# A change to a kernel

A Trainium2 kernel in Tile for eight cores. Each change is traced through the code before it is run; then its result is given, and at the end why.

## The inputs

From the reference program:

~~~python
kernel_name = 'mk_flamingo_gated_d1_seqx_r4_651730'
~~~

The reference program's inputs, by name, type and shape, before any split over the cores:

~~~text
x: bfloat16 [32, 128, 256]
ctx_1024: bfloat16 [32, 128, 256]
g_xattn: bfloat16 [1]
g_ffn: bfloat16 [1]
L0_xattn_wq_w: bfloat16 [256, 256]
L0_xattn_wq_b: bfloat16 [256]
L0_xattn_wk_w: bfloat16 [256, 256]
L0_xattn_wk_b: bfloat16 [256]
L0_xattn_wv_w: bfloat16 [256, 256]
L0_xattn_wv_b: bfloat16 [256]
L0_xattn_dense_w: bfloat16 [256, 256]
L0_xattn_dense_b: bfloat16 [256]
L0_ffn_router_w: bfloat16 [256, 14]
L0_ffn_w1: bfloat16 [14, 256, 512]
L0_ffn_b1: bfloat16 [14, 512]
L0_ffn_w2: bfloat16 [14, 512, 256]
L0_ffn_b2: bfloat16 [14, 256]
~~~

## The kernel

This version passes the check below. Parts that the changes do not touch are left out, as marked.

~~~python
import concourse.bass as bass
import concourse.tile as tile
from concourse import mybir
from concourse.libnrt import CoreAddress, get_dma_mask_from_physical, logical_to_physical_core_id
F32 = mybir.dt.float32
BF = mybir.dt.bfloat16
F16 = mybir.dt.float16
I32 = mybir.dt.int32
A = mybir.AluOpType
ACT = mybir.ActivationFunctionType
AX = mybir.AxisListType
ENG = mybir.EngineType
SH = ("core_a", "core_b", "hbm")
E_, C_ = 14, 32
NH = E_ * C_
NX = 4
def input_shard_spec():
    return {"x": (SH, None, None), "ctx_1024": (SH, None, None)}
def kernel(tc, ins, outs):
    nc = tc.nc
    with (
        tc.sbuf_pool(name="const", bufs=1) as cp,
        tc.sbuf_pool(name="work", bufs=2) as wp,
        tc.psum_pool(name="sm", bufs=4) as ps,
    ):
        mine = cp.tile([128, 4, 256], BF, name="mine")
        with tc.manual_schedule():
            compute(tc, ins, mine, cp, wp, ps)
        gather_out(tc, outs[0], mine, cp)
def gather_out(tc, out, mine, cp):
    nc = tc.nc
    every = cp.tile([128, 4, 8, 256], BF, name="every")
# ... lines 33 to 49 left out
def load_ids(nc, xidi, engine):
    return nc.values_load_multi_w_load_instructions(xidi[0:1, 0:NX], engines=[engine], min_val=0, max_val=E_ - 1, skip_runtime_bounds_check_because="a count of experts clamped to 13")[1]
def compute(tc, ins, mine, cp, wp, ps):
    nc = tc.nc
    V, S, T, G = nc.vector, nc.scalar, nc.tensor, nc.gpsimd
    xs = cp.tile([128, 4, 256], BF, name="xs")
    cs = cp.tile([128, 4, 256], BF, name="cs")
    wn = {nm: cp.tile([128, 2, 256], BF, name="wn_" + nm) for nm in ("wq", "wk", "wv", "dense")}
    def wload(eng, nm):
        eng.dma_start(out=wn[nm][:], in_=ins[f"L0_xattn_{nm}_w"][:, :].rearrange("(c p) i -> p c i", p=128))
    def bload(eng, dst, nm, b):
        eng.dma_start(out=dst[:, b : b + 2, :], in_=ins[nm][b : b + 2, :, :].rearrange("b p d -> p b d"))
    bcb = cp.tile([128, 2, 2], BF, name="bcb")
    rw = cp.tile([128, 2, E_], BF, name="rw")
    gg = cp.tile([128, 2], BF, name="gg")
    bdc = cp.tile([128, 2], BF, name="bdc")
    bdr = cp.tile([128, 256], BF, name="bdr")
    b1s = cp.tile([128, 512], BF, name="b1s")
    b2s = cp.tile([128, 256], BF, name="b2s")
    w1s = cp.tile([128, E_, 2, 512], BF, name="w1s")
    w2s = cp.tile([128, E_, 4, 256], BF, name="w2s")
    def load1(e):
        nc.sync.dma_start(out=w1s[:, e : e + 2], in_=ins["L0_ffn_w1"][e : e + 2].rearrange("e (k p) f -> p e k f", p=128))
    def load2(e):
        nc.sync.dma_start(out=w2s[:, e : e + 2], in_=ins["L0_ffn_w2"][e : e + 2].rearrange("e (k p) d -> p e k d", p=128))
# ... lines 75 to 101 left out
    xn = cp.tile([128, 4, 256], BF, name="xn")
    xnT = [cp.tile([128, 2, 256], BF, name="xnT%d" % h) for h in range(2)]
    xT = [cp.tile([128, 2, 256], BF, name="xT%d" % h) for h in range(2)]
    cT = [cp.tile([128, 2, 256], BF, name="cT%d" % h) for h in range(2)]
    mv = cp.tile([128, 4, 2], F32, name="mv")
    sts = cp.tile([128, 4, 6], F32, name="sts")
    rs1 = cp.tile([128, 4], F32, name="rs1")
    tg = cp.tile([128, 2], F32, name="tg")
    wT = {nm: cp.tile([128, 2, 256], BF, name="wT_" + nm) for nm in ("wk", "wv")}
    pm = cp.tile([128, 1], F32, name="pm")
    rwc = cp.tile([128, 2, E_], F32, name="rwc")
    rhl = cp.tile([128, 2, 2, E_], BF, name="rhl")
    KT = [cp.tile([128, 2, 256], BF, name="KT%d" % h) for h in range(2)]
    wqm = [cp.tile([128, 2, 2, 4, 2, 16], BF, name="wqm%d" % hh) for hh in range(2)]
    Qm = [[cp.tile([128, 2, 256], BF, name="Qm%d%d" % (h, hh)) for hh in range(2)] for h in range(2)]
    et = [cp.tile([128, 2, 16], F32, name="et%d" % h) for h in range(2)]
    Ve = [cp.tile([128, 2, 16, 17], BF, name="Ve%d" % h) for h in range(2)]
    x1 = cp.tile([128, 4, 256 + E_], F32, name="x1")
    OT = [cp.tile([128, 2, 128], BF, name="OT%d" % b) for b in range(4)]
    OH = cp.tile([128, 4, E_], BF, name="OH")
    lm = cp.tile([128, 4, E_], F32, name="lm")
    mx = cp.tile([128, 4], F32, name="mx")
    slot = cp.tile([128, 4], F32, name="slot")
    hN = cp.tile([128, 4, 256], BF, name="hN")
    mv2 = cp.tile([128, 4, 2], F32, name="mv2")
    st2 = cp.tile([128, 4, 6], F32, name="st2")
    rs2 = cp.tile([128, 4], F32, name="rs2")
    wt_ = cp.tile([128, 4], F32, name="wt_")
    nmr = cp.tile([128, 4], F32, name="nmr")
    P = cp.tile([128, 4, NH + 128], BF, name="P")
    wdr = cp.tile([128, 2, 256 + E_], BF, name="wdr")
    e0t = cp.tile([128, 1], BF, name="e0t")
    bdt = cp.tile([128, 2], BF, name="bdt")
    pes, rps, ops, dps, ons, otps, kps, qps, vps = {}, {}, {}, {}, {}, {}, {}, {}, {}
    ones = cp.tile([128, 512], BF, name="ones")
    V.memset(ones[:, 0:128], 1.0)
    V.memset(ones[:, 128:512], 1.0)
    eps = cp.tile([128, 1], F32, name="eps")
    V.memset(eps[:], 1e-5)
    nmean = cp.tile([128, 128], BF, name="nmean")
# ... lines 142 to 148 left out
    ident = cp.tile([128, 128], BF, name="ident")
    G.affine_select(out=ident[:], in_=ones[:, 0:128], pattern=[[1, 128]], compare_op=A.is_equal, fill=0.0, base=0, channel_multiplier=-1)
# ... lines 151 to 153 left out
    warm = pb.tile([128, 512], F32, name="warm", tag="big")
    for i in range(5):
        T.matmul(warm[:], lhsT=ones[:, 0:128], rhs=ones[:], start=True, stop=True)
    pi = cp.tile([128, 1], I32, name="pi")
    pim = cp.tile([128, 2], I32, name="pim")
    G.iota(pi[:], pattern=[[0, 1]], base=0, channel_multiplier=1)
    hsel = cp.tile([128, 8], BF, name="hsel")
    G.affine_select(out=hsel[:], in_=ones[:, 0:8], pattern=[[-16, 8]], compare_op=A.is_ge, fill=0.0, base=0, channel_multiplier=1)
    G.affine_select(out=hsel[:], in_=hsel[:], pattern=[[16, 8]], compare_op=A.is_ge, fill=0.0, base=15, channel_multiplier=-1)
    bqh = cp.tile([128, 2, 16], BF, name="bqh")
    G.memset(bqh[:], 0.0)
    ustr = cp.tile([128, 128], BF, name="ustr")
    G.affine_select(out=ustr[:], in_=ones[:, 0:128], pattern=[[1, 128]], compare_op=A.is_gt, fill=0.0, base=0, channel_multiplier=-1)
    tri = cp.tile([128, 128], BF, name="tri")
    G.affine_select(out=tri[:], in_=ones[:, 0:128], pattern=[[1, 128]], compare_op=A.is_ge, fill=0.0, base=0, channel_multiplier=-1)
    crow = cp.tile([128, 256 + E_], BF, name="crow")
    G.memset(crow[:], 0.0)
    e0 = cp.tile([128, 1], BF, name="e0")
    G.memset(e0[:], 0.0)
    G.memset(e0[0:1, :], 1.0)
    base = cp.tile([128, E_], BF, name="base")
    G.memset(base[:], 0.0)
    G.iota(base[0:1, :], pattern=[[256, E_]], base=-6144, channel_multiplier=0, allow_small_or_imprecise_dtypes=True)
    big = cp.tile([128, 128], BF, name="big")
    G.tensor_scalar(out=big[:], in0=ident[:], scalar1=4096.0, scalar2=None, op0=A.mult)
    iot = cp.tile([128, E_, C_], F16, name="iot")
    G.iota(iot[:], pattern=[[256, E_], [1, C_]], base=-2048, channel_multiplier=0, allow_small_or_imprecise_dtypes=True)
    EI = cp.tile([128, E_, C_], BF, name="EI")
    iop = cp.tile([128, 3], F32, name="iop")
    kv = cp.tile([128, NX, E_], F32, name="kv")
    ev = cp.tile([128, NX, E_], F32, name="ev")
    rv = cp.tile([128, NX, C_], F32, name="rv")
    k32 = cp.tile([128, NX], F32, name="k32")
    RB = cp.tile([128, 2, 2, 128], F16, name="RB")
    ovc = cp.tile([128, 4], F32, name="ovc")
    ovb = cp.tile([128, 2], BF, name="ovb")
    identh = cp.tile([128, 128], F16, name="identh")
    thr = cp.tile([128, 15], F32, name="thr")
    U2 = cp.tile([128, 3, E_], BF, name="U2")
    E3 = cp.tile([128, 2, 128], BF, name="E3")
    w1x = cp.tile([128, NX, 2, 512], BF, name="w1x")
    w2x = cp.tile([128, NX, 4, 256], BF, name="w2x")
    def moe_consts():
        G.memset(EI[:], 1.0)
        for q in range(4):
            G.affine_select(out=EI[32 * q : 32 * q + 32], in_=EI[32 * q : 32 * q + 32], pattern=[[1, E_], [0, C_]], compare_op=A.is_equal, fill=0.0, base=0, channel_multiplier=-1)
        G.tensor_copy(identh[:], ident[:])
        G.tensor_copy(E3[:, :, 0:64], EI[:, 12:14, :].rearrange("p e c -> p (e c)").unsqueeze(1).to_broadcast([128, 2, 64]))
    moe_consts()
    for c in range(2):
        G.tensor_tensor(out=bqh[:, c, 8 * c : 8 * c + 8], in0=hsel[:], in1=bcb[:, 0, c : c + 1].to_broadcast([128, 8]), op=A.mult)
    G.iota(thr[:], pattern=[[C_, 15]], base=0, channel_multiplier=0, allow_small_or_imprecise_dtypes=True)
    for i, op in enumerate((A.is_gt, A.is_ge, A.is_equal)):
        G.affine_select(out=U2[:, i], in_=ones[:, 0:E_], pattern=[[1, E_]], compare_op=op, fill=0.0, base=0, channel_multiplier=-1)
# ... lines 208 to 215 left out
    def transp(src, b):
        pt = ps.tile([128, 2, 256], BF, name="pt_in", tag="sm")
        for j in range(2):
            for c in range(2):
                T.transpose(pt[:, c, j * 128 : j * 128 + 128], src[:, b + j, c * 128 : c * 128 + 128], ident[:])
        return pt
    def wtransp(w):
        pt = ps.tile([128, 2, 256], BF, name="pt_w", tag="sm")
        for ic in range(2):
            for oc in range(2):
                T.transpose(pt[:, ic, oc * 128 : oc * 128 + 128], w[:, oc, ic * 128 : ic * 128 + 128], ident[:])
        return pt
    def stats(b):
        V.bn_stats(sts[:, b, :], xs[:, b, :])
    def aggr(b):
        V.bn_aggr(mv[:, b, :], sts[:, b, :])
    def norm1(b):
        V.tensor_scalar(out=xn[:, b, :], in0=xs[:, b, :], scalar1=mv[:, b, 0:1], scalar2=rs1[:, b : b + 1], op0=A.subtract, op1=A.mult)
    def rstd1(b):
        S.activation(rs1[:, b : b + 2], mv[:, b : b + 2, 1], ACT.Ln, bias=eps[:])
        S.activation(rs1[:, b : b + 2], rs1[:, b : b + 2], ACT.Exp, scale=-0.5)
    def project(nm, src, h, dst):
        dst[h] = ps.tile([128, 2, 256], F32, name=nm, tag="sm")
        for c in range(2):
            for ic in range(2):
                T.matmul(dst[h][:, c, :], lhsT=wT[nm][:, ic, c * 128 : c * 128 + 128], rhs=src[h][:, ic, :], start=c == 0 and ic == 0, stop=c == 1 and ic == 1)
    def queries(h):
        qps[h] = [ps.tile([128, 2, 256], F32, name="qp", tag="sm") for _ in range(2)]
        for hh in range(2):
            for c in range(2):
                for ic in range(2):
                    T.matmul(qps[h][hh][:, c, :], lhsT=wqm[hh][:, ic, c].rearrange("p g a d -> p (g a d)"), rhs=xnT[h][:, ic, :], start=c == 0 and ic == 0, stop=c == 1 and ic == 1)
    def values(h):
        vps[h] = ps.tile([128, 2, 256], F32, name="vp", tag="sm")
        for j in range(2):
            b = 2 * h + j
            for ic in range(2):
                T.matmul(vps[h][:, j, :], lhsT=cT[h][:, ic, j * 128 : j * 128 + 128], rhs=wT["wv"][:, ic, :], start=j == 0 and ic == 0, stop=j == 1 and ic == 1)
    tps = {}
    def key_factor(h):
        tps[h] = ps.tile([128, 2, 16], F32, name="tp", tag="sm")
        for j in range(2):
            b = 2 * h + j
            for c in range(2):
                T.matmul(tps[h][:, j, :], lhsT=KT[h][:, c, j * 128 : j * 128 + 128], rhs=bqh[:, c, :], start=j == 0 and c == 0, stop=j == 1 and c == 1)
    def key_exp(h):
        S.activation(et[h][:], tps[h][:], ACT.Exp, scale=0.25)
    def vext(h):
        V.tensor_tensor(out=Ve[h][:, :, :, 0:16], in0=vps[h][:].rearrange("p j (h d) -> p j h d", h=16), in1=et[h][:].unsqueeze(3).to_broadcast([128, 2, 16, 16]), op=A.mult)
        V.tensor_copy(Ve[h][:, :, :, 16], et[h][:])
    def scores(i):
        b, half = divmod(i, 2)
        sp = pb.tile([128, 2, 4, 128], F32, name="sp", tag="big")
# ... lines 269 to 279 left out
        pe = wp.tile([128, 8, 128], BF, name="pe", bufs=6)
# ... lines 281 to 284 left out
    def mask(i):
        V.tensor_tensor(out=pes[i][:], in0=pes[i][:], in1=tri[:].unsqueeze(1).to_broadcast([128, 8, 128]), op=A.mult)
    def pv(i):
        b, half = divmod(i, 2)
        if half == 0:
            ops[b] = ps.tile([128, 16, 17], F32, name="op_", tag="sm")
        pe = pes[i]
        for j in range(2):
            for c in range(2):
                for hh in range(2):
                    h = c * 8 + (2 * half + j) * 2 + hh
                    T.matmul(ops[b][:, h, :], lhsT=pe[:, j * 4 + c * 2 + hh, :], rhs=Ve[b // 2][:, b % 2, h, :], start=True, stop=True)
    rcs = cp.tile([128, 4, 16], F32, name="rcs")
    def denom(b):
        V.reciprocal(rcs[:, b, :], ops[b][:, :, 16])
    def heads_scale(b):
        On = wp.tile([128, 16, 16], BF, name="On")
        V.tensor_tensor(out=On[:], in0=ops[b][:, :, 0:16], in1=rcs[:, b, :].unsqueeze(2).to_broadcast([128, 16, 16]), op=A.mult)
        ons[b] = On
    def heads_out(b):
        denom(b)
        heads_scale(b)
    def heads_T(b):
        otp = ps.tile([128, 2, 128], BF, name="otp", tag="sm")
        Onf = ons[b][:].rearrange("p h d -> p (h d)")
        for c in range(2):
            T.transpose(otp[:, c, :], Onf[:, c * 128 : c * 128 + 128], ident[:])
        otps[b] = otp
    def heads_evac(b):
        S.copy(OT[b][:], otps[b][:]) if b > 0 else V.tensor_copy(OT[b][:], otps[b][:])
    def dense_pre(b):
        dp = ps.tile([128, 256 + E_], F32, name="dp", tag="sm") if b == 0 else ps2.tile([128, 256 + E_], F32, name="dp", tag="sm2")
        dps[b] = dp
        T.matmul(dp[:], lhsT=ones[:, 0:128], rhs=crow[:], start=True, stop=False)
        T.matmul(dp[:, 0:256], lhsT=ident[:], rhs=xs[:, b, :], start=False, stop=False)
        for c in range(2):
            T.matmul(dp[:, 256:], lhsT=xT[b // 2][:, c, 128 * (b % 2) : 128 * (b % 2) + 128], rhs=rhl[:, 0, c, :], start=False, stop=False)
            T.matmul(dp[:, 256:], lhsT=xT[b // 2][:, c, 128 * (b % 2) : 128 * (b % 2) + 128], rhs=rhl[:, 1, c, :], start=False, stop=False)
    def dense(b):
        dp = dps[b]
        for c in range(2):
            T.matmul(dp[:], lhsT=OT[b][:, c, :], rhs=wdr[:, c, :], start=False, stop=c == 1)
    def top1(b):
        V.reduce_max(mx[:, b : b + 1], dps[b][:, 256:], axis=AX.X)
    def onehot(b):
        V.tensor_scalar(out=OH[:, b, :], in0=dps[b][:, 256:], scalar1=mx[:, b : b + 1], scalar2=None, op0=A.is_equal)
    def stats2(b):
        V.bn_stats(st2[:, b, :], dps[b][:, 0:256])
    def aggr2(b):
        V.bn_aggr(mv2[:, b, :], st2[:, b, :])
    def rstd2(b, n=1):
        S.activation(rs2[:, b : b + n], mv2[:, b : b + n, 1], ACT.Ln, bias=eps[:])
        S.activation(rs2[:, b : b + n], rs2[:, b : b + n], ACT.Exp, scale=-0.5)
    def nmr2(b):
        G.tensor_scalar(out=nmr[:, b : b + 1], in0=mv2[:, b, 0:1], scalar1=rs2[:, b : b + 1], scalar2=-1.0, op0=A.mult, op1=A.mult)
    def norm2(b, eng):
        if eng is S:
            S.activation(hN[:, b, :], x1[:, b, 0:256], ACT.Identity, scale=rs2[:, b : b + 1], bias=nmr[:, b : b + 1])
        else:
            eng.tensor_scalar(out=hN[:, b, :], in0=x1[:, b, 0:256], scalar1=mv2[:, b, 0:1], scalar2=rs2[:, b : b + 1], op0=A.subtract, op1=A.mult)
    def keep(b):
        S.copy(x1[:, b, :], dps[b][:])
    def rank(b):
        rp = ps2.tile([128, E_], F32, name="rp", tag="rp", bufs=1) if b < 3 else ps2.tile([128, E_], F32, name="rp", tag="sm2", bufs=3)
        T.matmul(rp[:], lhsT=ones[:, 0:128], rhs=base[:], start=True, stop=False)
        if b % 2:
            T.matmul(rp[:], lhsT=ones[:, 0:128], rhs=OH[:, b - 1, :], start=False, stop=False)
        T.matmul(rp[:], lhsT=big[:], rhs=OH[:, b, :], start=False, stop=False)
        T.matmul(rp[:], lhsT=ustr[:], rhs=OH[:, b, :], start=False, stop=True)
        rps[b] = rp
    def slots(b):
        V.reduce_max(slot[:, b : b + 1], rps[b][:], axis=AX.X)
    def place(b, eng):
        eng.tensor_scalar(out=P[:, b, 0:NH], in0=iot[:].rearrange("p e c -> p (e c)"), scalar1=slot[:, b : b + 1], scalar2=None, op0=A.is_equal)
    sbc = cp.tile([128, 512], F16, name="sbc")
    Xg = cp.tile([128, 2, 2, 512], BF, name="Xg")
    def gps2():
        return [ps.tile([128, NH], F32, name="gp", tag="sm") for _ in range(2)]
    def warm_up(t, n):
        T.matmul(t[:, 0:n], lhsT=ones[:, 0:128], rhs=ones[:, 0:n], start=True, stop=True)
    def gather(gps, b):
        for c in range(2):
            T.matmul(gps[c][:], lhsT=hN[:, b, c * 128 : c * 128 + 128], rhs=P[:, b, 0:NH], start=b % 2 == 0, stop=b % 2 == 1)
    def spill_counts(cn):
        for h in range(2):
            for b in (2 * h, 2 * h + 1):
                T.matmul(cn[0:E_, h : h + 1], lhsT=OH[:, b, :], rhs=ones[:, 0:1], start=b == 0, stop=b == 3)
    def spill_blocks(cn):
        V.tensor_scalar(out=ovc[0:E_, 0:2], in0=cn[0:E_, 0:2], scalar1=float(C_), scalar2=0.0, op0=A.subtract, op1=A.max)
        V.tensor_tensor(out=ovc[0:E_, 2:3], in0=ovc[0:E_, 0:1], in1=ovc[0:E_, 1:2], op=A.add)
        tj = wp.tile([128, 15], F32, name="tj")
        V.tensor_scalar(out=tj[0:E_, :], in0=thr[0:E_, :], scalar1=ovc[0:E_, 2:3], scalar2=None, op0=A.is_lt, op1=A.add, accum_out=ovc[0:E_, 3:4])
        V.tensor_copy(ovb[0:E_, 1:2], ovc[0:E_, 0:1])
        V.tensor_copy(ovb[0:E_, 0:1], ovc[0:E_, 3:4])
    def spill_prefix(cxp):
        T.matmul(cxp[:, 0, :], lhsT=ovb[:, 0:1].to_broadcast([128, 128]), rhs=U2[:, 1, :], start=True, stop=False)
        T.matmul(cxp[:, 1, :], lhsT=ovb[:, 1:2].to_broadcast([128, 128]), rhs=U2[:, 2, :], start=False, stop=True)
    V.tensor_scalar(out=pim[:, 1:2], in0=pi[:], scalar1=31, scalar2=None, op0=A.bitwise_and)
    V.tensor_copy(pm[:], pim[:, 1:2])
    V.memset(ovb[:], 0.0)
    stats(0)
    stats(1)
    aggr(0)
    aggr(1)
    rstd1(0)
    stats(2)
    stats(3)
    ptk = wtransp(wn["wk"])
    S.copy(wT["wk"][:], ptk[:])
# ... lines 394 to 424 left out
    rsum = ps.tile([128, E_], F32, name="rsum", tag="sm")
    T.matmul(rsum[:], lhsT=nmean[:], rhs=rw[:, 0, :], start=True, stop=False)
    T.matmul(rsum[:], lhsT=nmean[:], rhs=rw[:, 1, :], start=False, stop=True)
    V.tensor_tensor(out=rwc[:], in0=rw[:], in1=rsum[:].unsqueeze(1).to_broadcast([128, 2, E_]), op=A.add)
    V.tensor_scalar(out=tg[:], in0=tg[:], scalar1=1.0, scalar2=None, op0=A.add)
    scores(2)
    S.copy(KT[1][:], kps[1][:])
# ... lines 432 to 436 left out
    vext(0)
    V.scalar_tensor_tensor(out=iop[:], in0=pm[:].to_broadcast([128, 3]), scalar=-7.0, in1=iop[:], op0=A.mult, op1=A.add)
    V.tensor_copy(rhl[:, 0], rwc[:])
    V.reciprocal(tg[:], tg[:])
    V.tensor_tensor(out=rhl[:, 1], in0=rwc[:], in1=rhl[:, 0], op=A.subtract)
    V.tensor_scalar(out=tg[:], in0=tg[:], scalar1=-2.0, scalar2=1.0, op0=A.mult, op1=A.add)
    V.tensor_scalar(out=e0t[:], in0=e0[:], scalar1=tg[:, 0:1], scalar2=None, op0=A.mult)
    V.tensor_scalar(out=bdt[:], in0=bdc[:], scalar1=tg[:, 0:1], scalar2=None, op0=A.mult)
    scores(4)
    key_factor(1)
    key_exp(1)
    ptd = wtransp(wn["dense"])
    V.tensor_scalar(out=wdr[:, :, 0:256], in0=ptd[:], scalar1=tg[:, 0:1], scalar2=None, op0=A.mult)
    values(1)
    pv(0)
    wrp = ps.tile([128, 2, E_], F32, name="wrp", tag="sm")
    for ic in range(2):
        for oc in range(2):
            T.matmul(wrp[:, ic, :], lhsT=wn["dense"][:, oc, ic * 128 : ic * 128 + 128], rhs=rhl[:, 0, oc, :], start=(ic == 0 and oc == 0), stop=(ic == 1 and oc == 1))
    V.tensor_scalar(out=wdr[:, :, 256:], in0=wrp[:], scalar1=tg[:, 0:1], scalar2=None, op0=A.mult)
    vext(1)
    scores(5)
# ... lines 459 to 461 left out
    crp = ps.tile([1, 256 + E_], F32, name="crp", tag="sm")
# ... lines 463 to 475 left out
    scores(7)
    pbc.__exit__(None, None, None)
    ps2c = tc.psum_pool(name="sm2", bufs=3)
    ps2 = ps2c.__enter__()
    pv(3)
    heads_out(1)
# ... lines 482 to 525 left out
    onehot(2)
    V.scalar_tensor_tensor(out=nmr[:, 1:2], in0=mv2[:, 1, 0:1], scalar=-1.0, in1=rs2[:, 1:2], op0=A.mult, op1=A.mult)
    onehot(3)
    norm2(1, S)
# ... lines 530 to 538 left out
    gather(gpa, 0)
    aggr2(2)
    aggr2(3)
    slots(2)
    slots(3)
    rstd2(2, 2)
    place(2, V)
    place(3, V)
    keep(3)
    gather(gpa, 1)
    S.copy(Xg[:, 0, 0, 0:NH], gpa[0][:])
    S.copy(Xg[:, 1, 0, 0:NH], gpa[1][:])
    G.tensor_tensor(out=lm[:], in0=x1[:, :, 256:], in1=mx[:].unsqueeze(2).to_broadcast([128, 4, E_]), op=A.subtract)
    G.tensor_tensor(out=lm[:], in0=lm[:], in1=rs2[:].unsqueeze(2).to_broadcast([128, 4, E_]), op=A.mult)
    okt = cp.tile([128, 256], BF, name="okt")
    for i, (t, lo, hi) in enumerate(((rcs[:].rearrange("p b h -> p (b h)"), 1e-25, 1e13), (et[0][:].rearrange("p b h -> p (b h)"), 1e-17, 1e17), (et[1][:].rearrange("p b h -> p (b h)"), 1e-17, 1e17))):
        n, o = (64, 0) if i == 0 else (32, 128 + 64 * (i - 1))
        G.tensor_scalar(out=okt[:, o : o + n], in0=t, scalar1=lo, scalar2=None, op0=A.is_ge)
        G.tensor_scalar(out=okt[:, o + n : o + 2 * n], in0=t, scalar1=hi, scalar2=None, op0=A.is_le)
    cn = ps2.tile([128, 64], F32, name="cn", tag="rp", bufs=1)
    cxp = cn[:, 8 : 8 + 2 * E_].rearrange("p (i e) -> p i e", i=2)
    spill_counts(cn)
    norm2(2, V)
    norm2(3, V)
    S.activation(lm[:], lm[:], ACT.Exp)
    S.preload_act_table_set("gelu_and_others")
    spill_blocks(cn)
    sloth = cp.tile([128, 4], F16, name="sloth")
    V.tensor_copy(sloth[:], slot[:])
    warm_up(gpb[0], 448)
    gather(gpb, 2)
    gather(gpb, 3)
    spill_prefix(cxp)
    bp = ps2.tile([128, 512], F32, name="bp", tag="sm2", bufs=3)
    for b in range(4):
        T.matmul(bp[:, b * 128 : b * 128 + 128], lhsT=sloth[:, b : b + 1].to_broadcast([128, 128]), rhs=identh[:], start=b == 0, stop=b == 3)
    V.tensor_copy(Xg[:, 0, 1, 0:NH], gpb[0][:])
    V.tensor_copy(Xg[:, 1, 1, 0:NH], gpb[1][:])
    S.copy(sbc[:], bp[:])
    HT = cp.tile([128, 4, 2, 512], BF, name="HT")
    BUFS = {"sm": (ps, 4), "sm2": (ps2, 3), "rp": (ps2, 1)}
    def bank(tag, shape, name):
        pool, n = BUFS[tag]
        return pool.tile(shape, F32, name=name, tag=tag, bufs=n)
    def bias1(lo, hi, tags):
        n = (hi - lo) * C_
        hps = [bank(t, [128, 2, n], "hp") for t in tags]
        for m in range(4):
            T.matmul(hps[m][:], lhsT=b1s[32 * m : 32 * m + 32, m * 128 : m * 128 + 128], rhs=EI[32 * m : 32 * m + 32, lo:hi, :].rearrange("p e c -> p (e c)").unsqueeze(1).to_broadcast([32, 2, n]), start=True, stop=False)
        return hps
    def mlp1(hps, m, lo, hi):
        for e in range(lo, hi):
            for k in range(2):
                T.matmul(hps[m][:, :, (e - lo) * C_ : (e - lo + 1) * C_], lhsT=w1s[:, e, k, m * 128 : m * 128 + 128], rhs=Xg[:, k, :, e * C_ : e * C_ + C_], start=False, stop=(k == 1 and e == hi - 1))
        S.activation(HT[:, m, :, lo * C_ : hi * C_], hps[m][:], ACT.Gelu)
    def mlp1x():
        hp = bank("sm", [128, 4, 2, 64], "hpx")
        for m in range(4):
            T.matmul(hp[:, m], lhsT=b1s[0:32, m * 128 : m * 128 + 128], rhs=E3[0:32, :, 64:128], start=m == 0, stop=False)
        for x in range(NX):
            h, s = divmod(x, 2)
            for m in range(4):
                for k in range(2):
                    T.matmul(
                        hp[:, m, h, s * C_ : s * C_ + C_],
                        lhsT=w1x[:, x, k, m * 128 : m * 128 + 128],
                        rhs=Xg[:, k, h, NH + s * C_ : NH + s * C_ + C_],
                        start=False,
                        stop=(m == 3 and x == NX - 1 and k == 1),
                    )
        S.activation(HT[:, :, :, NH:].rearrange("p m h s -> p (m h) s"), hp[:].rearrange("p m h s -> p (m h) s"), ACT.Gelu)
    order = [(0, 0), (0, 1), (0, 2), (1, 0), (0, 3), (1, 3), (1, 1), (1, 2)]
    tiles_of = {0: (0, 1, 2, 4, 5), 1: (3, 4, 5, 6, 7)}
    PT = cp.tile([128, 8, 512], BF, name="PT")
    iopx = cp.tile([128, 4], F32, name="iopx")
    Ys = cp.tile([128, 8, 256], BF, name="Ys")
    def pt_tile(eng, i):
        h, j = order[i]
        if j < 3:
            sl = slice(256 * h, 256 * h + 256)
            eng.tensor_scalar(out=PT[:, i, sl], in0=sbc[:, sl], scalar1=iop[:, j : j + 1], scalar2=None, op0=A.is_equal)
        else:
            for t in range(2):
                sl = slice(256 * t, 256 * t + 256)
                eng.tensor_scalar(out=PT[:, i, sl], in0=sbc[:, sl], scalar1=iopx[:, 2 * t + h : 2 * t + h + 1], scalar2=None, op0=A.is_equal)
    def mlp2(i):
        yp = yps[i // 2]
        h, j = order[i]
        for m in range(4):
            for a in range(4):
                e = 4 * j + a
                w = w2s[:, e, m, :] if e < E_ else w2x[:, 2 * h + e - E_, m, :]
                T.matmul(yp[a * 32 : a * 32 + 32, i % 2, :], lhsT=HT[:, m, h, e * C_ : e * C_ + C_], rhs=w, start=False, stop=(m == 3 and i % 2 == 1))
    def bias2():
        for r in range(2):
            for q in range(4):
                h, j = order[2 * q + r]
                lhsT = EI[32 * q : 32 * q + 32, 4 * j : 4 * j + 4, :].rearrange("p e c -> p (e c)") if j < 3 else E3[32 * q : 32 * q + 32, h, :]
                T.matmul(yps[q][:, r, :], lhsT=lhsT, rhs=b2s[32 * q : 32 * q + 32, :], start=r == 0, stop=False)
    def unperm(b):
        up = bank("sm", [128, 256], "up")
        ts = tiles_of[b // 2]
        for i in ts:
            T.matmul(up[:], lhsT=PT[:, i, b * 128 : b * 128 + 128], rhs=Ys[:, i, :], start=i == ts[0], stop=i == ts[-1])
        V.scalar_tensor_tensor(out=mine[:, b, :], in0=up[:], scalar=wt_[:, b : b + 1], in1=x1[:, b, 0:256], op0=A.mult, op1=A.add)
    def yevac(eng, q):
        o, i_ = Ys[:, 2 * q : 2 * q + 2, :], yps[q][:]
        if eng is S:
            S.copy(o, i_)
        else:
            V.tensor_copy(o, i_)
    def bc14(x):
        return x.unsqueeze(1).to_broadcast([128, NX, E_])
    le = cp.tile([128, NX, E_], F32, name="le")
    le2 = cp.tile([128, NX, E_], F32, name="le2")
    xid = cp.tile([128, NX], F32, name="xid")
    xidi = cp.tile([1, NX], I32, name="xidi")
    pre = cp.tile([128, NX], F32, name="pre")
    ova = cp.tile([128, NX], F32, name="ova")
    x256 = cp.tile([128, NX], F32, name="x256")
    nxt = cp.tile([1, 1], F32, name="nxt")
    off = cp.tile([128, NX, C_], F32, name="off")
    inv = cp.tile([128, NX, C_], F32, name="inv")
    def bcC(x):
        return x.unsqueeze(2).to_broadcast([128, NX, C_])
    def rcode(h):
        return RB[:, h, :, 64:128].rearrange("p t (s c) -> p t s c", s=2)
    def spill_ids():
        V.tensor_tensor(out=le[:], in0=bc14(cxp[:, 0, :]), in1=kv[:], op=A.is_le)
        V.reduce_sum(xid[:], le[:], axis=AX.X)
        V.tensor_copy(nxt[:], cxp[0:1, 0, E_ - 1 : E_])
        V.tensor_tensor(out=le2[:], in0=le[:], in1=bc14(cxp[:, 0, :]), op=A.mult)
        V.tensor_scalar(out=xidi[:], in0=xid[0:1, :], scalar1=float(E_ - 1), scalar2=None, op0=A.min)
    def spill_codes():
        V.tensor_tensor(out=le[:], in0=ev[:], in1=xid[:].unsqueeze(2).to_broadcast([128, NX, E_]), op=A.is_equal)
        V.reduce_max(pre[:], le2[:], axis=AX.X)
        V.tensor_tensor(out=le[:], in0=le[:], in1=bc14(cxp[:, 1, :]), op=A.mult)
        V.scalar_tensor_tensor(out=pre[:], in0=pre[:], scalar=-float(C_), in1=k32[:], op0=A.mult, op1=A.add)
        V.reduce_sum(ova[:], le[:], axis=AX.X)
        V.tensor_scalar(out=x256[:], in0=xid[:], scalar1=256.0, scalar2=float(C_ - 2048), op0=A.mult, op1=A.add)
        V.tensor_tensor(out=ova[:], in0=pre[:], in1=ova[:], op=A.subtract)
        V.tensor_tensor(out=pre[:], in0=pre[:], in1=x256[:], op=A.add)
        V.tensor_tensor(out=off[:], in0=rv[:], in1=bcC(ova[:]), op=A.add)
        V.tensor_tensor(out=x256[:], in0=x256[:], in1=ova[:], op=A.add)
        V.tensor_tensor(out=rcode(0), in0=ts(rv[:]), in1=ts(bcC(pre[:])), op=A.add)
        V.tensor_scalar(out=inv[:], in0=off[:], scalar1=0.0, scalar2=8192.0, op0=A.is_lt, op1=A.mult)
        V.tensor_tensor(out=off[:], in0=rv[:], in1=bcC(x256[:]), op=A.add)
        spill_place(0)
        V.tensor_tensor(out=rcode(1), in0=ts(off[:]), in1=ts(inv[:]), op=A.add)
        spill_place(1)
        spill_place(2)
        spill_place(3)
    def ts(x):
        return x.rearrange("p (t s) c -> p t s c", t=2)
    def spill_place(b):
        V.tensor_scalar(out=P[:, b, NH:].rearrange("p (t s) -> p t s", t=2), in0=RB[:, b // 2, :, 64:128], scalar1=slot[:, b : b + 1], scalar2=None, op0=A.is_equal)
    def spill_gather():
        xp = bank("sm", [128, 2, 128], "xp")
        for c in range(2):
            for b in range(4):
                T.matmul(xp[:, c, :], lhsT=hN[:, b, c * 128 : c * 128 + 128], rhs=P[:, b, NH:], start=(c == 0 and b == 0), stop=(c == 1 and b == 3))
        return xp
    def spill_w(eng, dst, src, ids, k):
        eng.tensor_copy(dst[:, k], src[:, bass.ds(ids[k], 1)].rearrange("p a k f -> p (a k) f"))
    def fill(shape, dt, name):
        return cp.tile(shape, dt, name="f_" + name)
    Qf, Kf, Vf = Xg, w1x[:, 1], w1x[:, 2].rearrange("p k (b d) -> p (k b) d", b=2)
    hT, w1f, w2f, Hf = w1x[:, 3], w1x[:, 0], w2x[:, 0], HT[:, :, 0, :]
    x21, x22, x23 = (w2x[:, i].rearrange("p m d -> p (m d)") for i in (1, 2, 3))
    sel, pf = x21[:, 0:512], x21[:, 512:1024].rearrange("p (h k) -> p h k", h=4)
# ... lines 709 to 717 left out
    def plain():
        V.reduce_sum(bqm[:], bqh[:].rearrange("p c (g a) -> p a c g", a=2), axis=AX.X)
        for h in range(2):
            sl = slice(256 * h, 256 * h + 256)
            for hh in range(2):
                V.tensor_tensor(out=Qf[:, hh, :, sl], in0=Qm[h][hh][:], in1=bqm[:, hh, :].unsqueeze(2).to_broadcast([128, 2, 256]), op=A.add)
            V.tensor_copy(Kf[:, :, sl], KT[h][:])
            vp = bank("sm", [128, 2, 256], "fv")
            for j in range(2):
                for ic in range(2):
                    T.matmul(vp[:, j, :], lhsT=cT[h][:, ic, j * 128 : j * 128 + 128], rhs=wT["wv"][:, ic, :], start=j + ic == 0, stop=j + ic == 2)
            V.tensor_copy(Vf[:, 2 * h : 2 * h + 2, :], vp[:])
        G.memset(negm[:], 0.0)
        G.affine_select(out=negm[:], in_=negm[:], pattern=[[-1, 128]], compare_op=A.is_ge, fill=-1e9, base=0, channel_multiplier=1)
        G.iota(rev[:], pattern=[[-1, E_]], base=E_, channel_multiplier=0, allow_small_or_imprecise_dtypes=True)
        with tc.For_i(0, 4) as b:
            plain_batch(b)
        V.memset(ec[:], 0.0)
        with tc.For_i(0, E_) as e:
            plain_expert(e)
        V.memset(wt_[:], 0.0)
        G.memset(HT[:], 0.0)
        G.memset(Ys[:], 0.0)
    def plain_batch(b):
        V.tensor_copy(Kb, Kf[:, :, bass.ds(b * 128, 128)])
# ... lines 743 to 746 left out
        for q in range(4):
            sq = bank("sm", [128, 4, 128], "fs")
            r = slice(32 * q, 32 * q + 32)
            for c in range(2):
                for hh in range(2):
                    T.matmul(sq[:, 2 * c + hh, :], lhsT=Qb[r, hh, c, :], rhs=Kb[r, c, :], start=True, stop=True)
            V.scalar_tensor_tensor(out=sf[:], in0=sq[:], scalar=0.25, in1=negm[:].unsqueeze(1).to_broadcast([128, 4, 128]), op0=A.mult, op1=A.add)
            V.reduce_max(m4[:], sf[:], axis=AX.X)
            V.tensor_tensor(out=sf[:], in0=sf[:], in1=m4[:].unsqueeze(2).to_broadcast([128, 4, 128]), op=A.subtract)
            S.activation(sf[:], sf[:], ACT.Exp)
            V.reduce_sum(s4[:], sf[:], axis=AX.X)
            V.reciprocal(s4[:], s4[:])
            V.tensor_tensor(out=pf, in0=sf[:], in1=s4[:].unsqueeze(2).to_broadcast([128, 4, 128]), op=A.mult)
            tp = ps.tile([128, 4, 128], BF, name="ft", tag="sm")
            for i in range(4):
                T.transpose(tp[:, i, :], pf[:, i, :], ident[:])
            V.tensor_copy(pT, tp[:])
            of = bank("sm", [128, 2, 2, 16], "fo")
            for c in range(2):
                for hh in range(2):
                    h = 8 * c + 2 * q + hh
                    T.matmul(of[:, c, hh, :], lhsT=pT[:, 2 * c + hh, :], rhs=Vb[:, 16 * h : 16 * h + 16], start=True, stop=True)
            V.tensor_copy(Of[:, :, q].rearrange("p c a d -> p c (a d)"), of[:].rearrange("p c a d -> p c (a d)"))
        for src, dst in ((Of[:].rearrange("p c q a d -> p (c q a d)"), OTf), (xb, xTf)):
            tp = ps.tile([128, 2, 128], BF, name="ft", tag="sm")
            for c in range(2):
                T.transpose(tp[:, c, :], src[:, c * 128 : c * 128 + 128], ident[:])
            V.tensor_copy(dst[:], tp[:])
        dp = bank("sm", [128, 256 + E_], "fd")
        T.matmul(dp[:], lhsT=ones[:, 0:128], rhs=crow[:], start=True, stop=False)
        T.matmul(dp[:, 0:256], lhsT=ident[:], rhs=xb, start=False, stop=False)
        for c in range(2):
            for i in range(2):
                T.matmul(dp[:, 256:], lhsT=xTf[:, c, :], rhs=rhl[:, i, c, :], start=False, stop=False)
            T.matmul(dp[:], lhsT=OTf[:, c, :], rhs=wdr[:, c, :], start=False, stop=c == 1)
        V.tensor_copy(x1[:, bass.ds(b, 1), 0:256].rearrange("p a d -> p (a d)"), dp[:, 0:256])
        V.reduce_max(c1[:, 0:1], dp[:, 256:], axis=AX.X)
        V.scalar_tensor_tensor(out=c14[:], in0=dp[:, 256:], scalar=c1[:, 0:1], in1=rev[:], op0=A.is_equal, op1=A.mult)
        V.reduce_max(c1[:, 1:2], c14[:], axis=AX.X)
        V.tensor_scalar(out=idf[:, bass.ds(b, 1)], in0=c1[:, 1:2], scalar1=-1.0, scalar2=float(E_), op0=A.mult, op1=A.add)
        V.bn_stats(bst[:], dp[:, 0:256])
        V.bn_aggr(c1[:, 2:4], bst[:])
        S.activation(c1[:, 4:5], c1[:, 3:4], ACT.Ln, bias=eps[:])
        S.activation(c1[:, 4:5], c1[:, 4:5], ACT.Exp, scale=-0.5)
        V.tensor_scalar(out=hf, in0=dp[:, 0:256], scalar1=c1[:, 2:3], scalar2=c1[:, 4:5], op0=A.subtract, op1=A.mult)
        V.tensor_scalar(out=e14[:], in0=dp[:, 256:], scalar1=c1[:, 0:1], scalar2=c1[:, 4:5], op0=A.subtract, op1=A.mult)
        S.activation(e14[:], e14[:], ACT.Exp)
        V.reduce_sum(c1[:, 5:6], e14[:], axis=AX.X)
        V.reciprocal(c1[:, 5:6], c1[:, 5:6])
        V.tensor_scalar(out=wf[:, bass.ds(b, 1)], in0=c1[:, 5:6], scalar1=tg[:, 1:2], scalar2=None, op0=A.mult)
        tp = ps.tile([128, 2, 128], BF, name="ft", tag="sm")
        for c in range(2):
            T.transpose(tp[:, c, :], hf[:, c * 128 : c * 128 + 128], ident[:])
        V.tensor_copy(hT[:, :, bass.ds(b * 128, 128)], tp[:])
    def plain_expert(e):
        G.tensor_copy(w1f, w1s[:, bass.ds(e, 1)].rearrange("p a k f -> p (a k) f"))
        G.tensor_copy(w2f, w2s[:, bass.ds(e, 1)].rearrange("p a k f -> p (a k) f"))
        V.tensor_scalar(out=sel, in0=pm[:].to_broadcast([128, 512]), scalar1=ec[:], scalar2=None, op0=A.is_equal)
        V.tensor_scalar(out=mk[:], in0=idf[:], scalar1=ec[:], scalar2=None, op0=A.is_equal)
        V.tensor_tensor(out=mk[:], in0=mk[:], in1=wf[:], op=A.mult)
        V.tensor_scalar(out=ec[:], in0=ec[:], scalar1=1.0, scalar2=None, op0=A.add)
        for m in range(4):
            hp = bank("sm", [128, 512], "fh")
            T.matmul(hp[:], lhsT=b1s[0:32, m * 128 : m * 128 + 128], rhs=sel[0:32, :], start=True, stop=False)
            for k in range(2):
                T.matmul(hp[:], lhsT=w1f[:, k, m * 128 : m * 128 + 128], rhs=hT[:, k, :], start=False, stop=k == 1)
            S.activation(Hf[:, m, :], hp[:], ACT.Gelu)
        for b in range(4):
            yp = bank("sm", [128, 256], "fy")
            T.matmul(yp[:], lhsT=sel[0:32, 0:128], rhs=b2s[0:32, :], start=True, stop=False)
            for m in range(4):
                T.matmul(yp[:], lhsT=Hf[:, m, b * 128 : b * 128 + 128], rhs=w2f[:, m, :], start=False, stop=m == 3)
            V.scalar_tensor_tensor(out=x1[:, b, 0:256], in0=yp[:], scalar=mk[:, b : b + 1], in1=x1[:, b, 0:256], op0=A.mult, op1=A.add)
    h1 = bias1(0, 8, ("sm2", "sm2", "sm", "sm"))
    mlp1(h1, 0, 0, 8)
    mlp1(h1, 1, 0, 8)
    spill_ids()
    xg_ = load_ids(nc, xidi, ENG.Pool)
    for k in range(2):
        spill_w(G, w1x, w1s, xg_, k)
    spill_codes()
    mlp1(h1, 2, 0, 8)
    mlp1(h1, 3, 0, 8)
    for h in range(2):
        G.tensor_scalar(out=E3[:, h, 64:128], in0=xid[:, 2 * h : 2 * h + 2].unsqueeze(2).to_broadcast([128, 2, C_]), scalar1=pm[:], scalar2=None, op0=A.is_equal)
    spill_w(G, w2x, w2s, xg_, 0)
    spill_w(G, w2x, w2s, xg_, 1)
    xv_ = load_ids(nc, xidi, ENG.DVE)
    for k in range(2, 4):
        spill_w(V, w1x, w1s, xv_, k)
    h2 = bias1(8, 14, ("sm", "sm", "sm2", "rp"))
    for m in range(4):
        mlp1(h2, m, 8, 14)
    xp = spill_gather()
    V.tensor_copy(Xg[:, :, :, NH:].rearrange("p c h s -> p (c h) s"), xp[:].rearrange("p c (h s) -> p (c h) s", h=2))
    ixp = bank("sm", [128, 4], "ixp")
    for t in range(2):
        for h in range(2):
            T.matmul(ixp[:, 2 * t + h : 2 * t + h + 1], lhsT=RB[0:1, t, h, :], rhs=identh[0:1, 0:1], start=t + h == 0, stop=t + h == 2)
    okp = bank("sm", [1, 312], "okp")
    T.matmul(okp[:, 0:256], lhsT=ones[:, 0:1], rhs=okt[:], start=True, stop=False)
    T.matmul(okp[:, 256:312], lhsT=ones[:, 0:1], rhs=OH[:].rearrange("p b e -> p (b e)"), start=False, stop=True)
    xs_ = load_ids(nc, xidi, ENG.Activation)
    for k in range(2, 4):
        S.copy(w2x[:, k], w2s[:, bass.ds(xs_[k], 1)].rearrange("p a k f -> p (a k) f"))
    yps = [bank(t, [128, 2, 256], "yp") for t in ("sm2", "sm2", "sm2", "rp")]
    bias2()
    for i in range(3):
        pt_tile(V, i)
    V.tensor_copy(iopx[:], ixp[:])
    fl = cp.tile([1, 4], F32, name="fl")
    flagi = cp.tile([1, 1], I32, name="flagi")
    V.reduce_sum(fl[:, 0:1], okp[:, 0:256], axis=AX.X)
    V.reduce_sum(fl[:, 1:2], okp[:, 256:312], axis=AX.X)
    V.tensor_scalar(out=fl[:, 2:3], in0=nxt[:], scalar1=float(NX), scalar2=None, op0=A.is_gt)
    V.scalar_tensor_tensor(out=fl[:, 2:3], in0=fl[:, 0:1], scalar=32768.0, in1=fl[:, 2:3], op0=A.not_equal, op1=A.add)
    V.scalar_tensor_tensor(out=flagi[:], in0=fl[:, 1:2], scalar=512.0, in1=fl[:, 2:3], op0=A.not_equal, op1=A.add)
    for i in range(2):
        mlp2(i)
    mlp1x()
    flag = nc.values_load(flagi[0:1, 0:1], min_val=0, max_val=3, skip_runtime_bounds_check_because="a sum of three comparisons")
    yevac(S, 0)
    pt_tile(G, 3)
    pt_tile(G, 6)
    pt_tile(G, 7)
    V.reduce_sum(wt_[:], lm[:], axis=AX.X)
    V.reciprocal(wt_[:], wt_[:])
    V.tensor_scalar(out=wt_[:], in0=wt_[:], scalar1=tg[:, 1:2], scalar2=None, op0=A.mult)
    pt_tile(V, 4)
    pt_tile(V, 5)
    mlp2(2)
    mlp2(4)
    mlp2(5)
    yevac(S, 2)
    mlp2(3)
    yevac(V, 1)
    with tc.If(flag != 0):
        plain()
    unperm(0)
    unperm(1)
    mlp2(6)
    mlp2(7)
    yevac(S, 3)
    unperm(2)
    unperm(3)
    ps2c.__exit__(None, None, None)
~~~

## The check

Each version is built for the chip and then run in the instruction-level simulator with its race detector on. The run must end, and the outputs must be finite and agree with the reference within bounds. A version can fail by a data race, a semaphore race, a deadlock, NaN or inf, wrong values, a read of memory that it has not written, or a refusal by the build. The simulator fills memory that was never written with NaN and refuses most reads of bytes that still belong to an earlier tile. Tile gives a tile its slot at its first write; tiles of one tag take their slots in the order in which the code first writes them, while other ready work may be reordered; a deadlock over slots is found when the kernel is built.

## Change 1, to the kernel above

~~~diff
--- before.py
+++ after.py
@@ -378,6 +378,8 @@
         V.tensor_copy(ovb[0:E_, 0:1], ovc[0:E_, 3:4])
     def spill_prefix(cxp):
         T.matmul(cxp[:, 0, :], lhsT=ovb[:, 0:1].to_broadcast([128, 128]), rhs=U2[:, 1, :], start=True, stop=False)
+        T.matmul(cn[0:1, 40:72], lhsT=ones[:, 0:1], rhs=okt[:, 0:32], start=False, stop=False)
+        T.matmul(cn[0:1, 72:128], lhsT=ones[:, 0:1], rhs=OH[:].rearrange("p b e -> p (b e)"), start=False, stop=False)
         T.matmul(cxp[:, 1, :], lhsT=ovb[:, 1:2].to_broadcast([128, 128]), rhs=U2[:, 2, :], start=False, stop=True)
     V.tensor_scalar(out=pim[:, 1:2], in0=pi[:], scalar1=31, scalar2=None, op0=A.bitwise_and)
     V.tensor_copy(pm[:], pim[:, 1:2])
@@ -548,14 +550,16 @@
     gather(gpa, 1)
     S.copy(Xg[:, 0, 0, 0:NH], gpa[0][:])
     S.copy(Xg[:, 1, 0, 0:NH], gpa[1][:])
-    G.tensor_tensor(out=lm[:], in0=x1[:, :, 256:], in1=mx[:].unsqueeze(2).to_broadcast([128, 4, E_]), op=A.subtract)
-    G.tensor_tensor(out=lm[:], in0=lm[:], in1=rs2[:].unsqueeze(2).to_broadcast([128, 4, E_]), op=A.mult)
     okt = cp.tile([128, 256], BF, name="okt")
     for i, (t, lo, hi) in enumerate(((rcs[:].rearrange("p b h -> p (b h)"), 1e-25, 1e13), (et[0][:].rearrange("p b h -> p (b h)"), 1e-17, 1e17), (et[1][:].rearrange("p b h -> p (b h)"), 1e-17, 1e17))):
         n, o = (64, 0) if i == 0 else (32, 128 + 64 * (i - 1))
         G.tensor_scalar(out=okt[:, o : o + n], in0=t, scalar1=lo, scalar2=None, op0=A.is_ge)
         G.tensor_scalar(out=okt[:, o + n : o + 2 * n], in0=t, scalar1=hi, scalar2=None, op0=A.is_le)
-    cn = ps2.tile([128, 64], F32, name="cn", tag="rp", bufs=1)
+    for n in (128, 64, 32):
+        G.tensor_tensor(out=okt[:, 0:n], in0=okt[:, 0:n], in1=okt[:, n : 2 * n], op=A.add)
+    G.tensor_tensor(out=lm[:], in0=x1[:, :, 256:], in1=mx[:].unsqueeze(2).to_broadcast([128, 4, E_]), op=A.subtract)
+    G.tensor_tensor(out=lm[:], in0=lm[:], in1=rs2[:].unsqueeze(2).to_broadcast([128, 4, E_]), op=A.mult)
+    cn = ps2.tile([128, 136], F32, name="cn", tag="rp", bufs=1)
     cxp = cn[:, 8 : 8 + 2 * E_].rearrange("p (i e) -> p i e", i=2)
     spill_counts(cn)
     norm2(2, V)
@@ -608,7 +612,8 @@
                     )
         S.activation(HT[:, :, :, NH:].rearrange("p m h s -> p (m h) s"), hp[:].rearrange("p m h s -> p (m h) s"), ACT.Gelu)
     order = [(0, 0), (0, 1), (0, 2), (1, 0), (0, 3), (1, 3), (1, 1), (1, 2)]
-    tiles_of = {0: (0, 1, 2, 4, 5), 1: (3, 4, 5, 6, 7)}
+    bank_of = [(0, 0), (0, 1), (1, 0), (3, 0), (2, 0), (2, 1), (3, 1), (4, 0)]
+    last_of = (1, 2, 5, 6, 7)
     PT = cp.tile([128, 8, 512], BF, name="PT")
     iopx = cp.tile([128, 4], F32, name="iopx")
     Ys = cp.tile([128, 8, 256], BF, name="Ys")
@@ -622,27 +627,27 @@
                 sl = slice(256 * t, 256 * t + 256)
                 eng.tensor_scalar(out=PT[:, i, sl], in0=sbc[:, sl], scalar1=iopx[:, 2 * t + h : 2 * t + h + 1], scalar2=None, op0=A.is_equal)
     def mlp2(i):
-        yp = yps[i // 2]
+        q, r = bank_of[i]
         h, j = order[i]
         for m in range(4):
             for a in range(4):
                 e = 4 * j + a
                 w = w2s[:, e, m, :] if e < E_ else w2x[:, 2 * h + e - E_, m, :]
-                T.matmul(yp[a * 32 : a * 32 + 32, i % 2, :], lhsT=HT[:, m, h, e * C_ : e * C_ + C_], rhs=w, start=False, stop=(m == 3 and i % 2 == 1))
-    def bias2():
-        for r in range(2):
-            for q in range(4):
-                h, j = order[2 * q + r]
-                lhsT = EI[32 * q : 32 * q + 32, 4 * j : 4 * j + 4, :].rearrange("p e c -> p (e c)") if j < 3 else E3[32 * q : 32 * q + 32, h, :]
-                T.matmul(yps[q][:, r, :], lhsT=lhsT, rhs=b2s[32 * q : 32 * q + 32, :], start=r == 0, stop=False)
-    def unperm(b):
-        up = bank("sm", [128, 256], "up")
-        ts = tiles_of[b // 2]
-        for i in ts:
-            T.matmul(up[:], lhsT=PT[:, i, b * 128 : b * 128 + 128], rhs=Ys[:, i, :], start=i == ts[0], stop=i == ts[-1])
-        V.scalar_tensor_tensor(out=mine[:, b, :], in0=up[:], scalar=wt_[:, b : b + 1], in1=x1[:, b, 0:256], op0=A.mult, op1=A.add)
-    def yevac(eng, q):
-        o, i_ = Ys[:, 2 * q : 2 * q + 2, :], yps[q][:]
+                T.matmul(yps[q][a * 32 : a * 32 + 32, r, :], lhsT=HT[:, m, h, e * C_ : e * C_ + C_], rhs=w, start=False, stop=(m == 3 and i in last_of))
+    def bias2(part):
+        for i, r in ((0, 0), (2, 32), (4, 64), (3, 96), (1, 0), (5, 64), (6, 96)) if part == 0 else ((7, 32),):
+            q, z = bank_of[i]
+            h, j = order[i]
+            lhsT = EI[r : r + 32, 4 * j : 4 * j + 4, :].rearrange("p e c -> p (e c)") if j < 3 else E3[r : r + 32, h, :]
+            T.matmul(yps[q][:, z, :], lhsT=lhsT, rhs=b2s[r : r + 32, :], start=z == 0, stop=False)
+    def unperm(b, tiles, first, last):
+        for i in tiles:
+            T.matmul(ups[b][:], lhsT=PT[:, i, b * 128 : b * 128 + 128], rhs=Ys[:, i, :], start=first and i == tiles[0], stop=last and i == tiles[-1])
+        if last:
+            V.scalar_tensor_tensor(out=mine[:, b, :], in0=ups[b][:], scalar=wt_[:, b : b + 1], in1=x1[:, b, 0:256], op0=A.mult, op1=A.add)
+    def yevac(eng, i, lo, hi):
+        st = 3 if (lo, hi) == (3, 7) else 1
+        o, i_ = Ys[:, lo:hi:st, :], yps[bank_of[i][0]][:, 0 : 1 if hi - lo == 1 else 2, :]
         if eng is S:
             S.copy(o, i_)
         else:
@@ -817,6 +822,11 @@
             for m in range(4):
                 T.matmul(yp[:], lhsT=Hf[:, m, b * 128 : b * 128 + 128], rhs=w2f[:, m, :], start=False, stop=m == 3)
             V.scalar_tensor_tensor(out=x1[:, b, 0:256], in0=yp[:], scalar=mk[:, b : b + 1], in1=x1[:, b, 0:256], op0=A.mult, op1=A.add)
+    fl = cp.tile([1, 4], F32, name="fl")
+    flagi = cp.tile([1, 1], I32, name="flagi")
+    def flag_sums():
+        V.reduce_sum(fl[:, 0:1], cn[0:1, 40:72], axis=AX.X)
+        V.reduce_sum(fl[:, 1:2], cn[0:1, 72:128], axis=AX.X)
     h1 = bias1(0, 8, ("sm2", "sm2", "sm", "sm"))
     mlp1(h1, 0, 0, 8)
     mlp1(h1, 1, 0, 8)
@@ -834,6 +844,10 @@
     xv_ = load_ids(nc, xidi, ENG.DVE)
     for k in range(2, 4):
         spill_w(V, w1x, w1s, xv_, k)
+    flag_sums()
+    V.tensor_scalar(out=fl[:, 2:3], in0=nxt[:], scalar1=float(NX), scalar2=None, op0=A.is_gt)
+    V.scalar_tensor_tensor(out=fl[:, 2:3], in0=fl[:, 0:1], scalar=32768.0, in1=fl[:, 2:3], op0=A.not_equal, op1=A.add)
+    V.scalar_tensor_tensor(out=flagi[:], in0=fl[:, 1:2], scalar=512.0, in1=fl[:, 2:3], op0=A.not_equal, op1=A.add)
     h2 = bias1(8, 14, ("sm", "sm", "sm2", "rp"))
     for m in range(4):
         mlp1(h2, m, 8, 14)
@@ -843,50 +857,47 @@
     for t in range(2):
         for h in range(2):
             T.matmul(ixp[:, 2 * t + h : 2 * t + h + 1], lhsT=RB[0:1, t, h, :], rhs=identh[0:1, 0:1], start=t + h == 0, stop=t + h == 2)
-    okp = bank("sm", [1, 312], "okp")
-    T.matmul(okp[:, 0:256], lhsT=ones[:, 0:1], rhs=okt[:], start=True, stop=False)
-    T.matmul(okp[:, 256:312], lhsT=ones[:, 0:1], rhs=OH[:].rearrange("p b e -> p (b e)"), start=False, stop=True)
     xs_ = load_ids(nc, xidi, ENG.Activation)
     for k in range(2, 4):
         S.copy(w2x[:, k], w2s[:, bass.ds(xs_[k], 1)].rearrange("p a k f -> p (a k) f"))
     yps = [bank(t, [128, 2, 256], "yp") for t in ("sm2", "sm2", "sm2", "rp")]
-    bias2()
+    bias2(0)
     for i in range(3):
         pt_tile(V, i)
     V.tensor_copy(iopx[:], ixp[:])
-    fl = cp.tile([1, 4], F32, name="fl")
-    flagi = cp.tile([1, 1], I32, name="flagi")
-    V.reduce_sum(fl[:, 0:1], okp[:, 0:256], axis=AX.X)
-    V.reduce_sum(fl[:, 1:2], okp[:, 256:312], axis=AX.X)
-    V.tensor_scalar(out=fl[:, 2:3], in0=nxt[:], scalar1=float(NX), scalar2=None, op0=A.is_gt)
-    V.scalar_tensor_tensor(out=fl[:, 2:3], in0=fl[:, 0:1], scalar=32768.0, in1=fl[:, 2:3], op0=A.not_equal, op1=A.add)
-    V.scalar_tensor_tensor(out=flagi[:], in0=fl[:, 1:2], scalar=512.0, in1=fl[:, 2:3], op0=A.not_equal, op1=A.add)
     for i in range(2):
         mlp2(i)
     mlp1x()
-    flag = nc.values_load(flagi[0:1, 0:1], min_val=0, max_val=3, skip_runtime_bounds_check_because="a sum of three comparisons")
-    yevac(S, 0)
+    yevac(S, 0, 0, 2)
+    pt_tile(V, 4)
+    pt_tile(V, 5)
     pt_tile(G, 3)
     pt_tile(G, 6)
     pt_tile(G, 7)
     V.reduce_sum(wt_[:], lm[:], axis=AX.X)
     V.reciprocal(wt_[:], wt_[:])
     V.tensor_scalar(out=wt_[:], in0=wt_[:], scalar1=tg[:, 1:2], scalar2=None, op0=A.mult)
-    pt_tile(V, 4)
-    pt_tile(V, 5)
+    flag = nc.values_load(flagi[0:1, 0:1], min_val=0, max_val=3, skip_runtime_bounds_check_because="a sum of three comparisons")
     mlp2(2)
+    yevac(V, 2, 2, 3)
     mlp2(4)
     mlp2(5)
-    yevac(S, 2)
-    mlp2(3)
-    yevac(V, 1)
+    yevac(S, 4, 4, 6)
     with tc.If(flag != 0):
         plain()
-    unperm(0)
-    unperm(1)
+    ups = [bank("sm", [128, 256], "up") for _ in range(2)]
+    for ts_ in ((0, 1, 2), (4, 5)):
+        for b in range(2):
+            unperm(b, ts_, ts_[0] == 0, ts_[0] == 4)
+    yps.append(bank("sm2", [128, 2, 256], "yp"))
+    ups += [bank("sm2", [128, 256], "up") for _ in range(2)]
+    bias2(1)
+    mlp2(3)
     mlp2(6)
+    yevac(S, 3, 3, 7)
     mlp2(7)
-    yevac(S, 3)
-    unperm(2)
-    unperm(3)
+    yevac(V, 7, 7, 8)
+    for ts_ in ((4, 5, 3, 6), (7,)):
+        for b in range(2, 4):
+            unperm(b, ts_, ts_[0] == 4, ts_[0] == 7)
     ps2c.__exit__(None, None, None)
~~~

### Trace

1. The hunks, in diff order.
 - `spill_prefix`: two matmuls into `cn[0:1, 40:72]` and `cn[0:1, 72:128]`, tag "rp".
 - `okt`: three folding adds on G; the two `lm` ops move after them; `cn` widens from 64 to 136.
 - `bank_of` and `last_of` replace `tiles_of`; `mlp2`, `bias2(part)`, `unperm` and `yevac` are re-indexed.
 - `fl`, `flagi` and `flag_sums` are defined before `h1`; the flag arithmetic runs before `h2`, and `okp` (tag "sm") is gone.
 - The tail: `bias2(0)`, four evacuations with other engines, `mlp2(3)` after the If, `ups` of two "sm" then two "sm2" tiles, and `yps[4]` as an "sm2" tile.

2. `okt` layout. i=0 has n=64, o=0 and fills 0:128. i=1 has n=32, o=128 and fills 128:192. i=2 has o=192 and fills 192:256. The folds run n=128 (0:128 += 128:256), n=64 (0:64 += 64:128), n=32 (0:32 += 32:64). In each, `out` equals `in0` exactly and `in1` is disjoint. An entry ends at most 8, exact in bf16. The full sum is 128·32·8 = 32768, the constant compared with `fl[:, 0:1]`. G works in SBUF only here, which is legal.

3. The `cn` bank. 136 fp32 are 544 bytes, inside one 2 KiB bank. `cxp` is columns 8:36, counts are 0:2, and the new columns are 40:72 (32 wide) and 72:128 (56 = 4·14, matching the OH rearrangement). Do the new `start=False` matmuls accumulate on stale bytes? The matmul just before, into `cxp[:, 0, :]`, has `start=True` over 128 partitions. The Trainium skill's PSUM page says that flag clears the written bits over the whole bank in the written quadrants, and that a later matmul without it overwrites where the bit is clear. So columns 40:128 on partition 0 are overwritten. The two column ranges are disjoint, so neither adds onto the other, and `cxp[:, 1, :]` is at 22:36. The cleared counts were already read, since the lhsT `ovb` comes from `spill_blocks`.

4. Names and operands in `spill_prefix`. `cn`, `okt` and `OH` are locals of `compute`, all assigned before the call `spill_prefix(cxp)`. `okt` is finished on G by code placed before `spill_counts`, and Tile orders T behind it. The last matmul of the group carries `stop=True`; `cxp[:, 0, :]`, read already in the passing code, has the same form of no stop of its own.

5. `flag_sums` and the rp slot. V reads `cn[0:1, 40:72]` and `cn[0:1, 72:128]`, both written in step 3. The next rp tile is the fourth of `h2`, first written after. Can T wait for V while V waits for T? V ahead of `flag_sums` has `spill_ids`, `spill_codes`, `spill_w` on `w1x` and the id load; none needs `h2`. T then waits for an earlier V instruction and nothing loops. `nxt` is written in `spill_ids` before its use, and `flagi` before `values_load`. The OH sum is 128·4 = 512 if each row has one hot entry.

6. `bias2(0)`. Tile 0 goes to bank index 0 half 0, rows 0:32, start; tile 2 to index 1, rows 32:64, start; tile 4 to index 2, rows 64:96, start; tile 3 to index 3, rows 96:128, start. Then tile 1 to index 0 half 1, tile 5 to index 2 half 1, tile 6 to index 3 half 1, with no start. Each second half meets clear bits and overwrites. Could two row tiles write one bank at once, a collision the PSUM page describes? Bank 0 gets rows 0 twice, bank 2 rows 64 twice, bank 3 rows 96 twice: every bank keeps one row tile. The operands are right: tiles 4 and 5 have j=3 and take `E3[64:96, 0/1]`; tile 6 is (1,1) and takes `EI[96:128, 4:8]`. EI is built in all four row groups, `E3[:, h, 64:128]` on all partitions.

7. `mlp2` by hand. i=0: (q,r)=(0,0), h=0, e=0..3. i=4: order (0,3), e=12..15, where 14 and 15 take `w2x[:, 0]` and `w2x[:, 1]`, and HT columns 448:512 from `mlp1x`, issued earlier. i=7: order (1,2), e=8..11, `yps[4]`, half 0. Stops: bank 0 at i=1, bank 1 at 2, bank 2 at 5, bank 3 at 6, bank 4 at 7; each is the last tile issued in its bank.

8. Evacuations. `yevac(S, 0, 0, 2)` copies both halves to Ys 0:2. `yevac(V, 2, 2, 3)` copies one half, so the unwritten half 1 of bank 1 is never read. `yevac(S, 4, 4, 6)` fills 4 and 5. `yevac(S, 3, 3, 7)` uses step 3, so Ys indices 3 and 6, from halves holding tiles 3 and 6. `yevac(V, 7, 7, 8)` fills 7. All eight Ys tiles are written before use. A stepped slice of a tile is not seen elsewhere in the printed code, which leaves a small doubt about the builder.

9. Slots at the end. sm2 has three slots, taken by `yps[0..2]`. Is `yps[4]` stuck? `yps[0]`, `yps[1]` and `yps[2]` have their last read in the evacuations before the If, so three slots come free. `yps[4]`, `ups[2]` and `ups[3]` take them, first written in that code order (`bias2(1)`, then the last loop). `ups[0]` and `ups[1]` take two of four sm slots; `ixp` is last read for `iopx` and `hpx` by the Gelu, both earlier. No cycle appears.

10. `unperm` chains. b=0,1: (0,1,2) starts at tile 0, then (4,5) stops at 5, and V writes `mine`. b=2,3: (4,5,3,6) starts at 4, then (7,) stops at 7. These are the old sets, the one for b=2,3 in another order. Each `ups` tile has its own bank, so interleaved chains do not clear each other. PT tiles 4 and 5 cover all 512 columns; 3, 6 and 7 cover 256:512, the columns b=2,3 read.

11. The If. `plain()` allocates only sm in the printed lines, and bank 3 (rp) holds its bias across it, untouched. After it HT, Ys and `wt_` are zero; the tiles computed afterwards (3, 6, 7) use `w2s` only, not the overwritten `w2x`, so a finite product is multiplied by zero. Part of `plain_batch` is left out; its printed pools are as stated.

12. Weighing. The riskiest new access is `flag_sums` reading `cn[0:1, 40:128]` out of a shared accumulation bank; it is closed by `start=True` on the first `spill_prefix` matmul and by `flag_sums()` standing before `h2`. The end-of-kernel sm2 reuse closes through the evacuations before the If. No fault was found, and the remaining doubt is the stepped slice. A pass is expected.

Verdict before the run: it passes the check (chance of passing: 87 in 100).

### Result

The version passed the check.

## Why change 1 passed

A near version deadlocked:

~~~text
concourse.bass_interp.DeadlockException: Deadlock detected!
Tile fv_1214 (needed by I-1209, BassTileConditionalBlock from kernel.py::888) is waiting for a slot of tag 'sm' of pool 'sm' (bufs=4); only 1 of that tag's slots is held (by yp_1139), but this control-flow block can't start until as many are free as its body uses.
If the tiles on a line above must be live at the same time, raise bufs= for their tag or give some of them another tag.
Core 0, ins I-1457, InstMatmult from kernel.py::645 deadlocked waiting for instruction I-1452, InstMemset from kernel.py::745 to complete in instruction I-1457
[cut]
~~~

From that version to this one:

~~~diff
--- before.py
+++ after.py
@@ -379,4 +379,6 @@
     def spill_prefix(cxp):
         T.matmul(cxp[:, 0, :], lhsT=ovb[:, 0:1].to_broadcast([128, 128]), rhs=U2[:, 1, :], start=True, stop=False)
+        T.matmul(cn[0:1, 40:72], lhsT=ones[:, 0:1], rhs=okt[:, 0:32], start=False, stop=False)
+        T.matmul(cn[0:1, 72:128], lhsT=ones[:, 0:1], rhs=OH[:].rearrange("p b e -> p (b e)"), start=False, stop=False)
         T.matmul(cxp[:, 1, :], lhsT=ovb[:, 1:2].to_broadcast([128, 128]), rhs=U2[:, 2, :], start=False, stop=True)
     V.tensor_scalar(out=pim[:, 1:2], in0=pi[:], scalar1=31, scalar2=None, op0=A.bitwise_and)
@@ -572,6 +574,4 @@
     gather(gpb, 3)
     spill_prefix(cxp)
-    T.matmul(cn[0:1, 40:72], lhsT=ones[:, 0:1], rhs=okt[:, 0:32], start=False, stop=False)
-    T.matmul(cn[0:1, 72:128], lhsT=ones[:, 0:1], rhs=OH[:].rearrange("p b e -> p (b e)"), start=False, stop=True)
     bp = ps2.tile([128, 512], F32, name="bp", tag="sm2", bufs=3)
     for b in range(4):
@@ -869,5 +869,4 @@
         mlp2(i)
     mlp1x()
-    yps.append(bank("sm", [128, 2, 256], "yp"))
     yevac(S, 0, 0, 2)
     pt_tile(V, 4)
@@ -880,5 +879,4 @@
     V.tensor_scalar(out=wt_[:], in0=wt_[:], scalar1=tg[:, 1:2], scalar2=None, op0=A.mult)
     flag = nc.values_load(flagi[0:1, 0:1], min_val=0, max_val=3, skip_runtime_bounds_check_because="a sum of three comparisons")
-    bias2(1)
     mlp2(2)
     yevac(V, 2, 2, 3)
@@ -888,8 +886,11 @@
     with tc.If(flag != 0):
         plain()
-    ups = [bank("sm", [128, 256], "up") for _ in range(2)] + [bank("sm2", [128, 256], "up") for _ in range(2)]
+    ups = [bank("sm", [128, 256], "up") for _ in range(2)]
     for ts_ in ((0, 1, 2), (4, 5)):
         for b in range(2):
             unperm(b, ts_, ts_[0] == 0, ts_[0] == 4)
+    yps.append(bank("sm2", [128, 2, 256], "yp"))
+    ups += [bank("sm2", [128, 256], "up") for _ in range(2)]
+    bias2(1)
     mlp2(3)
     mlp2(6)
~~~

The easiest place to break is the slot budget of tag `sm` around `with tc.If(flag != 0): plain()`. `plain()` allocates from `sm`, which has four slots. The rule, taken from the message for this block, is that it "can't start until as many are free as its body uses".

The near version put the fifth accumulator there with `yps.append(bank("sm", [128, 2, 256], "yp"))`. It first wrote that tile with `bias2(1)` before the If, and finished it with `mlp2(7)` and its evacuation after the If. The message names this tile, `yp_1139`, as the one slot held and `fv_1214` as the tile waiting. Work after the block releases the tile, and the block needs its slot. The matmul I-1457 waiting for the memset I-1452 is likely a consequence of the same cycle.

In the passing version `yps.append(bank("sm2", [128, 2, 256], "yp"))` and `bias2(1)` stand after the If. Before it the `sm` tiles `ixp` and `hpx` have their last readers, and `ups` is first written after it. The accumulator that does cross the block, `yps[3]`, sits in `rp`, and `yps[0]` to `yps[2]` sit in `sm2`; the printed body of `plain()` takes neither tag.

On a chip. No chip run of this version is shown, and a pass in the simulator leaves that open.

The trace in hindsight. The forecast was right. Steps 9 and 11 carried it: `ups` and `yps[4]` are written after the If, and bank 3 crosses it in `rp`. Neither stated the rule that the block needs its body's `sm` slots free before it starts, so the real risk was closed only in part; the risk ranked first was the `cn` read.

Step 1 is false: "four evacuations" should be five, the `yevac` calls starting at tiles 0, 2, 4, 3 and 7. The other numbers recount correctly, such as 128·32·8 = 32768. The pass settles the stepped-slice doubt of step 8. Step 11 rested partly on the left-out lines of `plain_batch`.

To carry over. When a PSUM accumulator is added near a Tile If, check whether its first write falls before the block and its last read after it, and whether its tag is one the block's body allocates from. Such a tile can keep the block from ever starting even with only one slot held.
